# A change to a kernel

A Trainium2 kernel in raw Bass. Each change is traced through the code before it is run; then its result is given, and at the end why.

## The inputs

From the reference program:

~~~python
kernel_name = 'mk_adaln_attn_ffn_d1_seqx_r8_5d1dbd'
~~~

The reference program's inputs, by name, type and shape:

~~~text
x: float32 [64, 32, 512]
itok_B_0_15: int32 [64]
itok_B_9_3973: int32 [64]
L0_cond_weights: float32 [16, 32, 32]
L0_attn_Wqkv: float32 [512, 384]
L0_attn_bqkv: float32 [384]
L0_attn_Wo: float32 [128, 512]
L0_attn_bo: float32 [512]
L0_cond2_conv_w: float32 [1, 1, 5]
L0_ffn_weight: float32 [512, 512]
L0_ffn_bias: float32 [512]
~~~

## The kernel

This version passes the check below. Parts that the changes do not touch are left out, as marked.

~~~python
from contextlib import ExitStack
import concourse.bass as bass
from concourse import mybir
ALU = mybir.AluOpType
ACT = mybir.ActivationFunctionType
AX = mybir.AxisListType
F32 = mybir.dt.float32
F32R = mybir.dt.float32r
BF16 = mybir.dt.bfloat16
I32 = mybir.dt.int32
U32 = mybir.dt.uint32
P = 128
SUB = 2
PART_ROWS = (0, 32, 64)
AHEAD = 6
BLOCK = 32
E4M3_MAX = 448.0
E4M3_EMAX = 8
ROUND_GAIN = float(2 ** 20)
ROUND_FLOOR = 1.5 * 2.0 ** -6 * ROUND_GAIN
EXP_MASK = 0x7F800000
MANTISSA = 1 << 23
AMAX_FLOOR = 2.0 ** (E4M3_EMAX - 126)
# ... lines 24 to 37 left out
):
    B, C, T = x.shape
    D = wo.shape[0]
    N = ffn_w.shape[0]
    TAPS = conv_w.shape[2]
    JB = P // C
    TILES = B * C // P
    UNITS = TILES // SUB
    TC = T // P
    NB = T // BLOCK
    TOK = SUB * P
    WBLOCKS = N // TOK
    STEPS = UNITS + WBLOCKS
    QSCALE = float(D) ** -0.5
# ... lines 52 to 55 left out
    with ExitStack() as ctx:
        def sb(name, shape, dt):
            return ctx.enter_context(nc.sbuf_tensor(name, shape, dt))
        def pb(name, shape, dt):
            return ctx.enter_context(nc.psum_tensor(name, shape, dt))
        def sem(name):
            return ctx.enter_context(nc.semaphore(name))
# ... lines 63 to 76 left out
        bias_rows = sb("bias_rows", [P, N], BF16)
        ones = sb("ones", [P, P], BF16)
        ident = sb("ident", [P, P], BF16)
# ... lines 80 to 103 left out
        x2 = sb("x2", [P, 3, SUB, T], F32)
# ... lines 105 to 117 left out
        amax = sb("amax", [P, 2, SUB, NB], F32)
        amax_g = sb("amax_g", [P, SUB, NB], F32)
        amax_e = sb("amax_e", [P, SUB, NB], F32)
        scale = sb("scale", [P, 2, SUB, NB], F32)
# ... lines 122 to 124 left out
        h_mag = sb("h_mag", [P, 2, SUB, T], BF16)
        h_sum = sb("h_sum", [P, SUB, T], F32)
        h_round = sb("h_round", [P, SUB, T], BF16)
        h_clip = sb("h_clip", [P, 2, SUB, T], BF16)
        xq = sb("xq", [P, 2, SUB, T], BF16)
        xq_t = sb("xq_t", [P, 2, TC, TOK], BF16)
        ffn_out = sb("ffn_out", [P, SUB, N], BF16)
        result = sb("result", [P, SUB, T], F32)
        ps_mix = [pb(f"ps_mix{t}", [P, TC, P], F32) for t in range(SUB)]
# ... lines 134 to 140 left out
        ps_tr = pb("ps_tr", [P, TC, TOK], BF16)
        ps_ffn = pb("ps_ffn", [P, N], F32)
# ... lines 143 to 153 left out
        stored = [sem(f"stored{t}") for t in range(SUB)]
# ... lines 155 to 178 left out
        mix_f_done = sem("mix_f_done")
        xc_lo_done = sem("xc_lo_done")
        exp_done = sem("exp_done")
        wo_done = sem("wo_done")
        x2_done = sem("x2_done")
        ysum_done = sem("ysum_done")
        gate_exp_done = sem("gate_exp_done")
        ffn_done = sem("ffn_done")
        ffn_out_done = sem("ffn_out_done")
        result_done = sem("result_done")
        qk_done = sem("qk_done")
        v_done = sem("v_done")
        q_copied = sem("q_copied")
        k_copied = sem("k_copied")
        v_t_copied = sem("v_t_copied")
        v_turned = sem("v_turned")
        v_copied = sem("v_copied")
# ... lines 196 to 209 left out
        amax_done = sem("amax_done")
        amax_e_done = sem("amax_e_done")
        scale_done = sem("scale_done")
# ... lines 213 to 215 left out
        h_sum_done = sem("h_sum_done")
        h_round_done = sem("h_round_done")
        h_clip_done = sem("h_clip_done")
        xq_done = sem("xq_done")
        tr_done = sem("tr_done")
        xq_t_done = sem("xq_t_done")
        block = ctx.enter_context(nc.Block())
        def is_unit(u):
            return 0 <= u < UNITS
        def gather_mix_w(queue, u, t):
            i = SUB * u + t
            for j in range(JB):
                b = i * JB + j
                k = queue.value_load(cond_row[0:1, b:b + 1], min_val=0,
                                     max_val=cond_w.shape[0] - 1)
                queue.dma_start(mix_w[C * j:C * (j + 1), u, t, C * j:C * (j + 1)],
                                cond_w[bass.ds(k, 1)].rearrange("k c d -> (k c) d")) \
                    .then_inc(mix_w_loaded[i], 16)
        @block.sync
        def _(sp):
            def load_x(u, t):
                nc.sync.dma_start(x_sb[:, u, t, :], x_v[SUB * u + t]).then_inc(x_loaded[u], 16)
            def store(u):
                for t in range(SUB):
                    sp.wait_ge(result_done, SUB * u + t + 1)
                    nc.sync.dma_start(out_v[SUB * u + t], result[:, t, :]) \
                        .then_inc(stored[t], 16)
            nc.sync.dma_start(cond_row[:], condition.rearrange("(a b) -> a b", a=1)) \
                .then_inc(cond_loaded, 16)
            load_x(0, 0)
            load_x(0, 1)
            sp.wait_ge(cond_loaded, 16)
            sp.wait_ge(mix_w_zeroed, 1)
            gather_mix_w(nc.sync, 0, 0)
            for u in range(1, UNITS):
                nc.sync.dma_start(x_sb[:, u], x_v[SUB * u:SUB * (u + 1)].rearrange("i p t -> p i t")) \
                    .then_inc(x_loaded[u], 32)
                for t in range(SUB):
                    gather_mix_w(nc.sync, u, t)
                if u >= AHEAD:
                    store(u - AHEAD)
            for u in range(UNITS - AHEAD, UNITS):
                store(u)
            for t in range(SUB):
                sp.wait_ge(stored[t], 16 * UNITS)
        @block.gpsimd
        def _(pool):
            nc.gpsimd.dma_start(len_i[:], length.partition_broadcast(P)).then_inc(len_loaded, 16)
            nc.gpsimd.dma_start(taps[:], conv_w.rearrange("a b k -> (a b k)").partition_broadcast(P)) \
                .then_inc(taps_loaded, 16)
            nc.gpsimd.iota(diag_i[:], [[-1, P]], base=TAPS // 2, channel_multiplier=1) \
                .then_inc(iota_done, 1)
            nc.gpsimd.iota(pos_i[:], [[1, T]], channel_multiplier=0).then_inc(iota_done, 1)
            pool.wait_ge(cond_loaded, 16)
            pool.wait_ge(mix_w_zeroed, 1)
            gather_mix_w(nc.gpsimd, 0, 1)
            nc.gpsimd.memset(bias_rows[:], 0.0).then_inc(bias_rows_zeroed, 1)
            nc.gpsimd.memset(prob_t[:], 0.0).then_inc(prob_t_zeroed, 1)
            nc.gpsimd.memset(ones[:], 1.0).then_inc(ones_done, 1)
            def residual(u):
                pool.wait_ge(x_loaded[u], 32)
                if u == 0:
                    pool.wait_ge(bo_loaded, 16)
                if u >= 2:
                    pool.wait_ge(x2_done, SUB * (u - 1))
                nc.gpsimd.tensor_tensor(xb[:, u % 2], x_sb[:, u],
                                        bo_row[:].to_broadcast([P, SUB, T]), ALU.add) \
                    .then_inc(xb_done, 1)
            def split_mix_lo(u, t):
                if u >= 2 and t == 0:
                    pool.wait_ge(v_done, u - 1)
                pool.wait_ge(mix_f_done, SUB * u + t + 1)
                tok = slice(t * P, (t + 1) * P)
                nc.gpsimd.tensor_tensor(xc_lo[:, u % 2, :, tok], mix_f[:, u % 2, :, tok],
                                        xc_hi[:, u % 2, :, tok].bitcast(F32), ALU.subtract) \
                    .then_inc(xc_lo_done, 1)
            def dequantise(v):
                pool.wait_ge(h_clip_done, v + 1)
                pool.wait_ge(scale_done, v + 1)
                if v >= 2:
                    pool.wait_ge(tr_done, v - 1)
                nc.gpsimd.tensor_tensor(
                    xq[:, v % 2].rearrange("p t (n k) -> p (t n) k", k=BLOCK),
                    h_clip[:, v % 2].rearrange("p t (n k) -> p (t n) k", k=BLOCK),
                    scale[:, v % 2].rearrange("p t n -> p (t n)").unsqueeze(2)
                    .to_broadcast([P, SUB * NB, BLOCK]), ALU.mult).then_inc(xq_done, 1)
            def final_sum(u, t):
                pool.wait_ge(ffn_out_done, SUB * u + t + 1)
                pool.wait_ge(x2_done, SUB * u + t + 1)
                if u >= 1:
                    pool.wait_ge(stored[t], 16 * u)
                nc.gpsimd.tensor_tensor(result[:, t, :], ffn_out[:, t, :], x2[:, u % 3, t, :],
                                        ALU.add).then_inc(result_done, 1)
            pool.wait_ge(wqkv_hi_done, 1)
            nc.gpsimd.tensor_tensor(wqkv_lo[:], wqkv_f[:], wqkv_hi[:].bitcast(F32),
                                    ALU.subtract).then_inc(wqkv_lo_done, 1)
            split_mix_lo(0, 0)
            split_mix_lo(0, 1)
            pool.wait_ge(wo_hi_done, 1)
            nc.gpsimd.tensor_tensor(wo_lo[:], wo_f[:], wo_hi[:].bitcast(F32), ALU.subtract) \
                .then_inc(wo_lo_done, 1)
            dequantise(0)
            split_mix_lo(1, 0)
            split_mix_lo(1, 1)
            for s in range(STEPS):
                if is_unit(s):
                    residual(s)
                if is_unit(s - 2):
                    final_sum(s - 2, 0)
                if is_unit(s + 2):
                    split_mix_lo(s + 2, 0)
                if s + 1 < STEPS:
                    dequantise(s + 1)
                if is_unit(s + 2):
                    split_mix_lo(s + 2, 1)
                if is_unit(s - 2):
                    final_sum(s - 2, 1)
        @block.tensor
        def _(pe):
            def mix(u):
                for t in range(SUB):
                    pe.wait_ge(x_loaded[u], 32)
                    pe.wait_ge(mix_w_loaded[SUB * u + t], 16 * JB)
                    if u >= 1:
                        pe.wait_ge(mix_f_done, SUB * (u - 1) + t + 1)
                    for c in range(TC):
                        mm = nc.tensor.matmul(ps_mix[t][:, c, :], x_sb[:, u, t, c * P:(c + 1) * P],
                                              mix_w[:, u, t, :], start=True, stop=True)
                    mm.then_inc(mix_done, 1)
            def passes(u):
                hi, lo = xc_hi[:, u % 2], xc_lo[:, u % 2]
                return [(a, b, c) for a, b in ((wqkv_hi, hi), (wqkv_lo, hi), (wqkv_hi, lo))
                        for c in range(TC)]
            def project_qk(u, which, first=0, last=3):
                if which == 0 and first == 0:
                    if u == 0:
                        pe.wait_ge(wqkv_hi_done, 1)
                        pe.wait_ge(wqkv_lo_done, 1)
                    else:
                        pe.wait_ge(k_copied, u)
                    pe.wait_ge(xc_hi_done, SUB * (u + 1))
                steps = passes(u)
                for n in range(first * TC, last * TC):
                    w, xt, c = steps[n]
                    if n == 2 * TC and which == 0:
                        pe.wait_ge(xc_lo_done, SUB * (u + 1))
                    mm = nc.tensor.matmul(ps_qk[:, which, :], w[:, c, which * D:(which + 1) * D],
                                          xt[:, c, :], start=(n == 0), stop=(n == len(steps) - 1))
                if which == 1:
                    mm.then_inc(qk_done, 1)
            def project_v(u):
                if u >= 1:
                    pe.wait_ge(v_copied, u)
                steps = passes(u)
                for n, (w, xt, c) in enumerate(steps):
                    mm = nc.tensor.matmul(ps_v[:], w[:, c, 2 * D:3 * D], xt[:, c, :],
                                          start=(n == 0), stop=(n == len(steps) - 1))
                mm.then_inc(v_done, 1)
            def turn_v(u):
                if u == 0:
                    pe.wait_ge(ident_done, 2)
                pe.wait_ge(v_t_copied, u + 1)
                for t in range(SUB):
                    tok = slice(t * P, (t + 1) * P)
                    mm = nc.tensor.transpose(ps_v[:, tok], v_t[:, tok], ident_f[:])
                mm.then_inc(v_turned, 1)
            def scores(u):
                pe.wait_ge(q_copied, u + 1)
                pe.wait_ge(k_copied, u + 1)
                if u >= 1:
                    pe.wait_ge(o_hi_done, u)
                    pe.wait_ge(o_lo_done, u)
                for t in range(SUB):
                    for j in range(JB):
                        tok = slice(t * P + j * C, t * P + (j + 1) * C)
                        mm = nc.tensor.matmul(ps_s[j * C:(j + 1) * C, t, :], q_t[:, u % 2, tok],
                                              k_t[:, u % 2, tok], start=True, stop=True)
                mm.then_inc(scores_done, 1)
            def attend(u):
                pe.wait_ge(v_copied, u + 1)
                pe.wait_ge(prob_t_done, JB * (u + 1))
                pe.wait_ge(exp_done, SUB * (u + 1))
                for t in range(SUB):
                    mm = nc.tensor.matmul(ps_o[:, t * P:(t + 1) * P], v_sb[:, u % 2, t, :],
                                          prob_t[:, t, :], start=True, stop=True)
                mm.then_inc(pv_done, 1)
            def project_out(u, t):
                if u == 0 and t == 0:
                    pe.wait_ge(wo_hi_done, 1)
                    pe.wait_ge(wo_lo_done, 1)
                if t == 0:
                    pe.wait_ge(o_hi_done, u + 1)
                    pe.wait_ge(o_lo_done, u + 1)
                if t == 0 and u > 0:
                    pe.wait_ge(gate_exp_done, SUB * u)
                if t > 0:
                    pe.wait_ge(x2_done, SUB * u + t)
                tok = slice(t * P, (t + 1) * P)
                for n, (o, w) in enumerate(((o_hi, wo_hi), (o_hi, wo_lo), (o_lo, wo_hi))):
                    mm = nc.tensor.matmul(ps_wo[:], o[:, tok], w[:], start=(n == 0), stop=(n == 2))
                mm.then_inc(wo_done, 1)
            def convolve(u):
                if u == 0:
                    pe.wait_ge(band_done, 1)
                pe.wait_ge(ysum_done, SUB * (u + 1))
                nc.tensor.matmul(ps_conv, band[:], ysum[:], start=True, stop=True) \
                    .then_inc(conv_done, 1)
            def transpose(v):
                if v == 0:
                    pe.wait_ge(ident_done, 1)
                pe.wait_ge(xq_done, v + 1)
                if v >= 1:
                    pe.wait_ge(xq_t_done, v)
                for c in range(TC):
                    for t in range(SUB):
                        mm = nc.tensor.transpose(ps_tr[:, c, t * P:(t + 1) * P],
                                                 xq[:, v % 2, t, c * P:(c + 1) * P], ident[:])
                mm.then_inc(tr_done, 1)
            def ffn(u, t):
                if u == 0 and t == 0:
                    pe.wait_ge(bias_done, len(PART_ROWS))
                    pe.wait_ge(ones_done, 1)
                pe.wait_ge(xq_t_done, WBLOCKS + u + 1)
                if u > 0 or t > 0:
                    pe.wait_ge(ffn_out_done, SUB * u + t)
                nc.tensor.matmul(ps_ffn[:], ones[:], bias_rows[:], start=True, stop=False)
                for c in range(TC):
                    mm = nc.tensor.matmul(ps_ffn[:], xq_t[:, u % 2, c, t * P:(t + 1) * P],
                                          wq_t[:, c, :], start=False, stop=(c == TC - 1))
                mm.then_inc(ffn_done, 1)
            mix(0)
            project_qk(0, 0)
            project_qk(0, 1)
            mix(1)
            scores(0)
            project_v(0)
            for s in range(STEPS):
                transpose(s)
                if is_unit(s + 1):
                    project_qk(s + 1, 0, 0, 2)
                if is_unit(s):
                    turn_v(s)
                if is_unit(s + 1):
                    project_qk(s + 1, 0, 2, 3)
                if is_unit(s):
                    attend(s)
                if is_unit(s - 2):
                    ffn(s - 2, 0)
                if is_unit(s):
                    project_out(s, 0)
                if is_unit(s + 2):
                    mix(s + 2)
                if is_unit(s):
                    project_out(s, 1)
                if is_unit(s + 1):
                    project_qk(s + 1, 1)
                if is_unit(s - 2):
                    ffn(s - 2, 1)
                if is_unit(s):
                    convolve(s)
                if is_unit(s + 1):
                    scores(s + 1)
                if is_unit(s + 1):
                    project_v(s + 1)
        @block.scalar
        def _(act):
# ... lines 482 to 485 left out
            nc.scalar.dma_start(bqkv_sb[:], bqkv.rearrange("(k d) -> d k", d=D),
                                allow_slow_non_contiguous=True).then_inc(bqkv_loaded, 16)
            def late_loads():
                nc.scalar.dma_start(bias_row[:], ffn_b.partition_broadcast(P)) \
                    .then_inc(bias_loaded, 16)
                nc.scalar.dma_start(bo_row[:, 0, :], bo.partition_broadcast(P)) \
                    .then_inc(bo_loaded, 16)
                nc.scalar.dma_start(wo_f[:], wo).then_inc(wo_loaded, 16)
                nc.scalar.dma_start(ffn_w_f[:, SUB:2 * SUB],
                                    ffn_w[TOK:2 * TOK].rearrange("(n p) t -> p n t", p=P)) \
                    .then_inc(ffn_w_loaded[1], 16)
            def split_weights():
                act.wait_ge(wqkv_loaded, 16)
                nc.scalar.activation(wqkv_hi[:], wqkv_f[:], ACT.Copy).then_inc(wqkv_hi_done, 1)
                act.wait_ge(bqkv_loaded, 16)
                nc.scalar.mul(bq_scaled[:], bqkv_sb[:, 0:1], QSCALE).then_inc(bq_done, 1)
            def split_wo():
                act.wait_ge(wo_loaded, 16)
                nc.scalar.activation(wo_hi[:], wo_f[:], ACT.Copy).then_inc(wo_hi_done, 1)
            def exp_scores(u):
                act.wait_ge(negmax_done, u + 1)
                if u >= 1:
                    act.wait_ge(prob_n_done, u)
                for t in range(SUB):
                    nc.scalar.activation(prob[:, t, :], ps_s[:, t, :], ACT.Exp,
                                         bias=negmax[:, t:t + 1],
                                         accum_out=psum_row[:, t:t + 1]).then_inc(exp_done, 1)
            def copy_mix(u):
                if u >= 2:
                    act.wait_ge(v_done, u - 1)
                    act.wait_ge(xc_lo_done, SUB * (u - 1))
                for t in range(SUB):
                    act.wait_ge(mix_done, SUB * u + t + 1)
                    tok = slice(t * P, (t + 1) * P)
                    nc.scalar.activation(xc_hi[:, u % 2, :, tok], ps_mix[t][:], ACT.Copy) \
                        .then_inc(xc_hi_done, 1)
                    nc.scalar.activation(mix_f[:, u % 2, :, tok], ps_mix[t][:], ACT.Copy) \
                        .then_inc(mix_f_done, 1)
            def magnitude(v):
                if v >= 2:
                    act.wait_ge(h_round_done, v - 1)
                for t in range(SUB):
                    act.wait_ge(h_done, SUB * v + t + 1)
                    nc.scalar.activation(h_mag[:, v % 2, t, :], h[:, v % 2, t, :], ACT.Abs,
                                         scale=ROUND_GAIN).then_inc(h_mag_done, 1)
            def copy_o_hi(u):
                act.wait_ge(pv_done, u + 1)
                if u >= 1:
                    act.wait_ge(wo_done, SUB * u)
                nc.scalar.activation(o_hi[:], ps_o, ACT.Copy).then_inc(o_hi_done, 1)
            def copy_qk(u):
                act.wait_ge(qk_done, u + 1)
                if u == 0:
                    act.wait_ge(bq_done, 1)
                if u >= 2:
                    act.wait_ge(scores_done, u - 1)
                nc.scalar.activation(q_t[:, u % 2], ps_qk[:, 0, :], ACT.Identity,
                                     bias=bq_scaled[:], scale=QSCALE).then_inc(q_copied, 1)
                nc.scalar.activation(k_t[:, u % 2], ps_qk[:, 1, :], ACT.Identity,
                                     bias=bqkv_sb[:, 1:2]).then_inc(k_copied, 1)
            def copy_v_t(u):
                act.wait_ge(v_done, u + 1)
                if u >= 1:
                    act.wait_ge(v_turned, u)
                nc.scalar.activation(v_t[:], ps_v[:], ACT.Identity, bias=bqkv_sb[:, 2:3]) \
                    .then_inc(v_t_copied, 1)
            def copy_v(u):
                act.wait_ge(v_turned, u + 1)
                if u >= 2:
                    act.wait_ge(pv_done, u - 1)
                nc.scalar.activation(v_sb[:, u % 2], ps_v[:].rearrange("p (t d) -> p t d", t=SUB),
                                     ACT.Copy).then_inc(v_copied, 1)
            def exp_gate(u):
                act.wait_ge(conv_done, u + 1)
                if u == 0:
                    act.wait_ge(neg_len_done, 1)
                if u >= 2:
                    act.wait_ge(gate_den_done, u - 1)
                for t in range(SUB):
                    i = SUB * u + t
                    nc.scalar.activation(eg[:, u % 2, t:t + 1], ps_conv[:, t:t + 1], ACT.Exp,
                                         scale=neg_len_inv[:, i:i + 1]).then_inc(gate_exp_done, 1)
            def copy_transposed(v):
                act.wait_ge(tr_done, v + 1)
                if v >= WBLOCKS + 2:
                    act.wait_ge(ffn_done, SUB * (v - WBLOCKS - 1))
                dst = wq_t[:, :, v * TOK:(v + 1) * TOK] if v < WBLOCKS else xq_t[:, v % 2]
                nc.scalar.activation(dst, ps_tr[:], ACT.Copy).then_inc(xq_t_done, 1)
            def copy_ffn(u, t):
                act.wait_ge(ffn_done, SUB * u + t + 1)
                if u >= 1:
                    act.wait_ge(result_done, SUB * (u - 1) + t + 1)
                nc.scalar.activation(ffn_out[:, t, :], ps_ffn[:], ACT.Copy).then_inc(ffn_out_done, 1)
            split_weights()
            late_loads()
            copy_mix(0)
            magnitude(0)
            split_wo()
            copy_qk(0)
            copy_mix(1)
            exp_scores(0)
            copy_v_t(0)
            for s in range(STEPS):
                copy_transposed(s)
                if is_unit(s):
                    copy_v(s)
                    copy_o_hi(s)
                if s + 1 < STEPS:
                    magnitude(s + 1)
                if is_unit(s - 2):
                    copy_ffn(s - 2, 0)
                if is_unit(s + 2):
                    copy_mix(s + 2)
                if is_unit(s + 1):
                    copy_qk(s + 1)
                if is_unit(s - 2):
                    copy_ffn(s - 2, 1)
                if is_unit(s):
                    exp_gate(s)
                if is_unit(s + 1):
                    exp_scores(s + 1)
                if is_unit(s + 1):
                    copy_v_t(s + 1)
        @block.vector
        def _(dve):
            def iotas():
                dve.wait_ge(iota_done, 2)
                nc.vector.tensor_copy(pos_f[:], pos_i[:]).then_inc(iota_f_done, 1)
                nc.vector.tensor_copy(diag_f[:], diag_i[:]).then_inc(iota_f_done, 1)
                dve.wait_ge(iota_f_done, 2)
                nc.vector.tensor_scalar(ident[:], diag_f[:], float(TAPS // 2), None, ALU.is_equal) \
                    .then_inc(ident_done, 1)
                nc.vector.tensor_scalar(ident_f[:], diag_f[:], float(TAPS // 2), None,
                                        ALU.is_equal).then_inc(ident_done, 1)
            def lengths():
                dve.wait_ge(len_loaded, 16)
                for j in range(JB):
                    p = slice(j * C, (j + 1) * C)
                    nc.vector.tensor_copy(len_f[p, :],
                                          len_i[p, :].rearrange("p (i j) -> p i j", j=JB)[:, :, j]) \
                        .then_inc(len_f_done, 1)
                dve.wait_ge(len_f_done, JB)
                nc.vector.reciprocal(len_inv[:], len_f[:]).then_inc(len_inv_done, 1)
                dve.wait_ge(len_inv_done, 1)
                nc.vector.tensor_scalar(neg_len_inv[:], len_inv[:], -1.0, None, ALU.mult) \
                    .then_inc(neg_len_done, 1)
            def band_matrix():
                nc.vector.memset(same[:], 0.0).then_inc(same_zeroed, 1)
                dve.wait_ge(same_zeroed, 1)
                for j in range(JB):
                    p = slice(j * C, (j + 1) * C)
                    nc.vector.memset(same[p, p], 1.0).then_inc(same_done, 1)
                dve.wait_ge(taps_loaded, 16)
                for k in range(TAPS):
                    nc.vector.tensor_scalar(band_k[:, k, :], diag_f[:], float(k), taps[:, k:k + 1],
                                            ALU.is_equal, ALU.mult).then_inc(band_parts, 1)
                dve.wait_ge(band_parts, TAPS)
                dve.wait_ge(same_done, JB)
                for k in range(1, TAPS):
                    if k >= 2:
                        dve.wait_ge(band_sums, k - 1)
                    nc.vector.tensor_tensor(band_k[:, 0, :], band_k[:, 0, :], band_k[:, k, :],
                                            ALU.add).then_inc(band_sums, 1)
                dve.wait_ge(band_sums, TAPS - 1)
                nc.vector.tensor_tensor(band[:], band_k[:, 0, :], same[:], ALU.mult) \
                    .then_inc(band_done, 1)
            def split_bias():
                dve.wait_ge(bias_loaded, 16)
                dve.wait_ge(bias_rows_zeroed, 1)
                rest = bias_row
                n = 0
                for k, row in enumerate(PART_ROWS):
                    if k < 2:
                        nc.vector.tensor_copy(bias_part[:, k, :], rest[:]).then_inc(bias_chain, 1)
                        n += 1
                        dve.wait_ge(bias_chain, n)
                        nc.vector.tensor_tensor(bias_rest[:, k, :], rest[:], bias_part[:, k, :],
                                                ALU.subtract).then_inc(bias_chain, 1)
                        n += 1
                        nc.vector.tensor_copy(bias_rows[row:row + 1, :],
                                              bias_part[row:row + 1, k, :]).then_inc(bias_done, 1)
                        dve.wait_ge(bias_chain, n)
                        rest = bias_rest[:, k, :]
                    else:
                        nc.vector.tensor_copy(bias_rows[row:row + 1, :], rest[row:row + 1, :]) \
                            .then_inc(bias_done, 1)
            def score_max(u):
                dve.wait_ge(scores_done, u + 1)
                if u >= 1:
                    dve.wait_ge(exp_done, SUB * u)
                nc.vector.tensor_reduce(negmax[:], ps_s, AX.X, ALU.max, negate=True) \
                    .then_inc(negmax_done, 1)
            def softmax_steps(u):
# ... lines 679 to 682 left out
                nc.vector.tensor_tensor(prob_n[:], prob[:],
                                        prob_inv[:].unsqueeze(2).to_broadcast([P, SUB, C]),
                                        ALU.mult).then_inc(prob_n_done, 1)
                yield
                dve.wait_ge(prob_n_done, u + 1)
# ... lines 688 to 694 left out
            def copy_o_lo(u):
                dve.wait_ge(o_hi_done, u + 1)
                nc.vector.tensor_tensor(o_lo[:], ps_o, o_hi[:].bitcast(F32), ALU.subtract) \
                    .then_inc(o_lo_done, 1)
            def residual_sum(u, t):
                if t == 0:
                    dve.wait_ge(xb_done, u + 1)
                if u >= 3:
                    dve.wait_ge(result_done, SUB * (u - 3) + t + 1)
                dve.wait_ge(wo_done, SUB * u + t + 1)
                nc.vector.tensor_tensor(x2[:, u % 3, t, :], ps_wo[:], xb[:, u % 2, t, :],
                                        ALU.add).then_inc(x2_done, 1)
            def masked_sums(u):
                if u >= 1:
                    dve.wait_ge(conv_done, u)
                for t in range(SUB):
                    i = SUB * u + t
                    dve.wait_ge(x2_done, i + 1)
                    nc.vector.scalar_tensor_tensor(out=masked[:, t, :], in0=pos_f[:],
                                                   scalar=len_f[:, i:i + 1], in1=x2[:, u % 3, t, :],
                                                   op0=ALU.is_lt, op1=ALU.mult,
                                                   accum_out=ysum[:, t:t + 1]) \
                        .then_inc(ysum_done, 1)
            def block_max(v):
                if v < WBLOCKS:
                    dve.wait_ge(ffn_w_loaded[v], 16)
                    src = ffn_w_f[:, SUB * v:SUB * (v + 1)]
                else:
                    dve.wait_ge(x2_done, SUB * (v - WBLOCKS + 1))
                    src = x2[:, (v - WBLOCKS) % 3]
                nc.vector.tensor_reduce(amax[:, v % 2].rearrange("p t n -> p (t n)"),
                                        src.rearrange("p t (n k) -> p (t n) k", k=BLOCK),
                                        AX.X, ALU.max, apply_absolute_value=True) \
                    .then_inc(amax_done, 1)
            def gate_steps(v):
                u = v - WBLOCKS
                top = amax[:, v % 2]
                if v >= WBLOCKS:
                    g = gate[:].unsqueeze(2).to_broadcast([P, SUB, NB])
                    dve.wait_ge(gate_exp_done, SUB * (u + 1))
                    nc.vector.tensor_scalar(gate_den[:], eg[:, u % 2], 1.0, None, ALU.add) \
                        .then_inc(gate_den_done, 1)
                    yield
                    dve.wait_ge(gate_den_done, u + 1)
                    nc.vector.reciprocal(gate[:], gate_den[:]).then_inc(gate_done, 1)
                    yield
                    dve.wait_ge(gate_done, u + 1)
                    dve.wait_ge(amax_done, v + 1)
                    nc.vector.tensor_tensor(amax_g[:], top, g, ALU.mult).then_inc(amax_g_done, 1)
                    yield
                    dve.wait_ge(amax_g_done, u + 1)
                    top = amax_g[:]
                dve.wait_ge(amax_done, v + 1)
                nc.vector.tensor_scalar(amax_e[:].bitcast(U32), top.bitcast(U32), EXP_MASK, None,
                                        ALU.bitwise_and).then_inc(amax_e_done, 1)
                yield
                dve.wait_ge(amax_e_done, v + 1)
                if v >= 2:
                    dve.wait_ge(xq_done, v - 1)
                nc.vector.tensor_scalar(scale[:, v % 2], amax_e[:], AMAX_FLOOR,
                                        2.0 ** -E4M3_EMAX, ALU.max, ALU.mult) \
                    .then_inc(scale_done, 1)
                yield
                dve.wait_ge(scale_done, v + 1)
                nc.vector.tensor_scalar(inv[:].bitcast(I32), scale[:, v % 2].bitcast(I32), -1.0,
                                        float(254 * MANTISSA), ALU.mult, ALU.add) \
                    .then_inc(inv_done, 1)
                yield
                dve.wait_ge(inv_done, v + 1)
                if v >= WBLOCKS:
                    nc.vector.tensor_tensor(inv_g[:], inv[:], g, ALU.mult).then_inc(inv_g_done, 1)
                    yield
                    dve.wait_ge(inv_g_done, u + 1)
            def scaled(v):
                src = ffn_w_f[:, SUB * v:SUB * (v + 1)] if v < WBLOCKS else x2[:, (v - WBLOCKS) % 3]
                by = inv if v < WBLOCKS else inv_g
                for t in range(SUB):
                    nc.vector.tensor_tensor(
                        h[:, v % 2, t, :].rearrange("p (n k) -> p n k", k=BLOCK),
                        src[:, t, :].rearrange("p (n k) -> p n k", k=BLOCK),
                        by[:, t, :].unsqueeze(2).to_broadcast([P, NB, BLOCK]), ALU.mult) \
                        .then_inc(h_done, 1)
            def round_sum(v):
                for t in range(SUB):
                    dve.wait_ge(h_mag_done, SUB * v + t + 1)
                    nc.vector.scalar_tensor_tensor(out=h_sum[:, t, :], in0=h_mag[:, v % 2, t, :],
                                                   scalar=ROUND_FLOOR, in1=h[:, v % 2, t, :],
                                                   op0=ALU.max, op1=ALU.add) \
                        .then_inc(h_sum_done, 1)
            def round_back(v):
                dve.wait_ge(h_sum_done, SUB * (v + 1))
                nc.vector.scalar_tensor_tensor(out=h_round[:], in0=h_mag[:, v % 2],
                                               scalar=ROUND_FLOOR, in1=h_sum[:],
                                               op0=ALU.max, op1=ALU.subtract) \
                    .then_inc(h_round_done, 1)
                dve.wait_ge(h_round_done, v + 1)
                if v >= 2:
                    dve.wait_ge(xq_done, v - 1)
                nc.vector.tensor_scalar(h_clip[:, v % 2], h_round[:], E4M3_MAX, -E4M3_MAX,
                                        ALU.min, ALU.max).then_inc(h_clip_done, 1)
            nc.vector.memset(mix_w[:], 0.0).then_inc(mix_w_zeroed, 1)
            iotas()
            lengths()
            def drained(steps):
                for _ in steps:
                    pass
            block_max(0)
            drained(gate_steps(0))
            scaled(0)
            band_matrix()
            round_sum(0)
            round_back(0)
            block_max(1)
            split_bias()
            score_max(0)
            for s in range(STEPS):
                small = [gate_steps(s + 1)] if s + 1 < STEPS else []
                small += [softmax_steps(s)] if is_unit(s) else []
                while small:
                    small = [c for c in small if next(c, 0) is None]
                if s + 1 < STEPS:
                    scaled(s + 1)
                if is_unit(s):
                    copy_o_lo(s)
                if s + 1 < STEPS:
                    round_sum(s + 1)
                if is_unit(s):
                    residual_sum(s, 0)
                if s + 1 < STEPS:
                    round_back(s + 1)
                if is_unit(s):
                    residual_sum(s, 1)
                    masked_sums(s)
                    block_max(s + WBLOCKS)
                if is_unit(s + 1):
                    score_max(s + 1)
_INS = ['x', 'itok_B_0_15', 'itok_B_9_3973', 'L0_cond_weights', 'L0_attn_Wqkv', 'L0_attn_bqkv', 'L0_attn_Wo',
        'L0_attn_bo', 'L0_cond2_conv_w', 'L0_ffn_weight', 'L0_ffn_bias']
_OUTS = [((64, 32, 512), 'float32')]
def kernel(**inputs):
    import numpy as _np
    import concourse.bacc as _bacc
    from concourse import mybir as _mybir
# ... lines 838 to 840 left out
    for name in _INS:
        a = _np.ascontiguousarray(inputs[name])
        arrays[f"in_{name}_dram"] = a
        args.append(nc.dram_tensor(f"in_{name}_dram", a.shape, _mybir.dt.from_np(a.dtype), kind="ExternalInput").ap())
    for i, (shape, dtype) in enumerate(_OUTS):
        dt = _mybir.dt.from_np(_np.dtype(dtype))
        args.append(nc.dram_tensor(f"out_{i}_dram", shape, dt, kind="ExternalOutput").ap())
# ... lines 848 to 852 left out
~~~

## The check

Each version is built for the chip and then run in the instruction-level simulator with its race detector on. The run must end, and the outputs must be finite and agree with the reference within bounds. A version can fail by a data race, a semaphore race, a deadlock, NaN or inf, wrong values, a read of memory that it has not written, or a refusal by the build. The simulator fills memory that was never written with NaN and refuses most reads of bytes that still belong to an earlier tile.

## Change 1, to the kernel above

~~~diff
--- before.py
+++ after.py
@@ -12,7 +12,7 @@
 P = 128
 SUB = 2
 PART_ROWS = (0, 32, 64)
-AHEAD = 6
+AHEAD = 5
 BLOCK = 32
 E4M3_MAX = 448.0
 E4M3_EMAX = 8
@@ -186,6 +186,7 @@
         ffn_done = sem("ffn_done")
         ffn_out_done = sem("ffn_out_done")
         result_done = sem("result_done")
+        last_result_done = sem("last_result_done")
         qk_done = sem("qk_done")
         v_done = sem("v_done")
         q_copied = sem("q_copied")
@@ -222,6 +223,28 @@
         block = ctx.enter_context(nc.Block())
         def is_unit(u):
             return 0 <= u < UNITS
+        def ffn_bank(u, t):
+            return ps_ffn[:] if u < UNITS - 2 or t == 0 else \
+                ps_mix[u - (UNITS - 2)][:].rearrange("p c k -> p (c k)")
+        def dequantise(engine, v, t0=0, t1=SUB):
+            engine.wait_ge(h_clip_done, SUB * v + t1)
+            engine.wait_ge(scale_done, v + 1)
+            if v >= 2:
+                engine.wait_ge(tr_done, SUB * (v - 1))
+            engine.tensor_tensor(
+                xq[:, v % 2, t0:t1].rearrange("p t (n k) -> p (t n) k", k=BLOCK),
+                h_clip[:, v % 2, t0:t1].rearrange("p t (n k) -> p (t n) k", k=BLOCK),
+                scale[:, v % 2, t0:t1].rearrange("p t n -> p (t n)").unsqueeze(2)
+                .to_broadcast([P, (t1 - t0) * NB, BLOCK]), ALU.mult) \
+                .then_inc(xq_done, t1 - t0)
+        def final_sum(engine, u, t):
+            engine.wait_ge(ffn_out_done, SUB * u + t + 1)
+            engine.wait_ge(x2_done, SUB * u + t + 1)
+            if u >= 1:
+                engine.wait_ge(stored[t], 16 * u)
+            engine.tensor_tensor(result[:, t, :], ffn_out[:, t, :], x2[:, u % 3, t, :],
+                                 ALU.add) \
+                .then_inc(result_done if u < UNITS - 1 else last_result_done, 1)
         def gather_mix_w(queue, u, t):
             i = SUB * u + t
             for j in range(JB):
@@ -237,7 +260,10 @@
                 nc.sync.dma_start(x_sb[:, u, t, :], x_v[SUB * u + t]).then_inc(x_loaded[u], 16)
             def store(u):
                 for t in range(SUB):
-                    sp.wait_ge(result_done, SUB * u + t + 1)
+                    if u < UNITS - 1:
+                        sp.wait_ge(result_done, SUB * u + t + 1)
+                    else:
+                        sp.wait_ge(last_result_done, t + 1)
                     nc.sync.dma_start(out_v[SUB * u + t], result[:, t, :]) \
                         .then_inc(stored[t], 16)
             nc.sync.dma_start(cond_row[:], condition.rearrange("(a b) -> a b", a=1)) \
@@ -289,23 +315,6 @@
                 nc.gpsimd.tensor_tensor(xc_lo[:, u % 2, :, tok], mix_f[:, u % 2, :, tok],
                                         xc_hi[:, u % 2, :, tok].bitcast(F32), ALU.subtract) \
                     .then_inc(xc_lo_done, 1)
-            def dequantise(v):
-                pool.wait_ge(h_clip_done, v + 1)
-                pool.wait_ge(scale_done, v + 1)
-                if v >= 2:
-                    pool.wait_ge(tr_done, v - 1)
-                nc.gpsimd.tensor_tensor(
-                    xq[:, v % 2].rearrange("p t (n k) -> p (t n) k", k=BLOCK),
-                    h_clip[:, v % 2].rearrange("p t (n k) -> p (t n) k", k=BLOCK),
-                    scale[:, v % 2].rearrange("p t n -> p (t n)").unsqueeze(2)
-                    .to_broadcast([P, SUB * NB, BLOCK]), ALU.mult).then_inc(xq_done, 1)
-            def final_sum(u, t):
-                pool.wait_ge(ffn_out_done, SUB * u + t + 1)
-                pool.wait_ge(x2_done, SUB * u + t + 1)
-                if u >= 1:
-                    pool.wait_ge(stored[t], 16 * u)
-                nc.gpsimd.tensor_tensor(result[:, t, :], ffn_out[:, t, :], x2[:, u % 3, t, :],
-                                        ALU.add).then_inc(result_done, 1)
             pool.wait_ge(wqkv_hi_done, 1)
             nc.gpsimd.tensor_tensor(wqkv_lo[:], wqkv_f[:], wqkv_hi[:].bitcast(F32),
                                     ALU.subtract).then_inc(wqkv_lo_done, 1)
@@ -314,22 +323,22 @@
             pool.wait_ge(wo_hi_done, 1)
             nc.gpsimd.tensor_tensor(wo_lo[:], wo_f[:], wo_hi[:].bitcast(F32), ALU.subtract) \
                 .then_inc(wo_lo_done, 1)
-            dequantise(0)
+            dequantise(nc.gpsimd, 0)
             split_mix_lo(1, 0)
             split_mix_lo(1, 1)
             for s in range(STEPS):
                 if is_unit(s):
                     residual(s)
-                if is_unit(s - 2):
-                    final_sum(s - 2, 0)
+                if is_unit(s - 2) and s < STEPS - 1:
+                    final_sum(nc.gpsimd, s - 2, 0)
                 if is_unit(s + 2):
                     split_mix_lo(s + 2, 0)
-                if s + 1 < STEPS:
-                    dequantise(s + 1)
+                if s + 1 < STEPS - 1:
+                    dequantise(nc.gpsimd, s + 1)
                 if is_unit(s + 2):
                     split_mix_lo(s + 2, 1)
-                if is_unit(s - 2):
-                    final_sum(s - 2, 1)
+                if is_unit(s - 2) and s < STEPS - 1:
+                    final_sum(nc.gpsimd, s - 2, 1)
         @block.tensor
         def _(pe):
             def mix(u):
@@ -420,27 +429,31 @@
                 pe.wait_ge(ysum_done, SUB * (u + 1))
                 nc.tensor.matmul(ps_conv, band[:], ysum[:], start=True, stop=True) \
                     .then_inc(conv_done, 1)
-            def transpose(v):
+            def transpose(v, t):
                 if v == 0:
                     pe.wait_ge(ident_done, 1)
-                pe.wait_ge(xq_done, v + 1)
-                if v >= 1:
-                    pe.wait_ge(xq_t_done, v)
+                pe.wait_ge(xq_done, SUB * v + t + 1)
+                if v >= 1 and t == 0:
+                    pe.wait_ge(xq_t_done, SUB * v)
                 for c in range(TC):
-                    for t in range(SUB):
-                        mm = nc.tensor.transpose(ps_tr[:, c, t * P:(t + 1) * P],
-                                                 xq[:, v % 2, t, c * P:(c + 1) * P], ident[:])
+                    mm = nc.tensor.transpose(ps_tr[:, c, t * P:(t + 1) * P],
+                                             xq[:, v % 2, t, c * P:(c + 1) * P], ident[:])
                 mm.then_inc(tr_done, 1)
             def ffn(u, t):
                 if u == 0 and t == 0:
                     pe.wait_ge(bias_done, len(PART_ROWS))
                     pe.wait_ge(ones_done, 1)
-                pe.wait_ge(xq_t_done, WBLOCKS + u + 1)
-                if u > 0 or t > 0:
+                pe.wait_ge(xq_t_done, SUB * (WBLOCKS + u) + t + 1)
+                bank = ffn_bank(u, t)
+                if u >= UNITS - 2 and t > 0:
+                    pe.wait_ge(mix_f_done, TILES)
+                elif u == UNITS - 1:
+                    pe.wait_ge(ffn_out_done, SUB * u - 1)
+                elif u > 0 or t > 0:
                     pe.wait_ge(ffn_out_done, SUB * u + t)
-                nc.tensor.matmul(ps_ffn[:], ones[:], bias_rows[:], start=True, stop=False)
+                nc.tensor.matmul(bank, ones[:], bias_rows[:], start=True, stop=False)
                 for c in range(TC):
-                    mm = nc.tensor.matmul(ps_ffn[:], xq_t[:, u % 2, c, t * P:(t + 1) * P],
+                    mm = nc.tensor.matmul(bank, xq_t[:, u % 2, c, t * P:(t + 1) * P],
                                           wq_t[:, c, :], start=False, stop=(c == TC - 1))
                 mm.then_inc(ffn_done, 1)
             mix(0)
@@ -450,7 +463,8 @@
             scores(0)
             project_v(0)
             for s in range(STEPS):
-                transpose(s)
+                for t in range(SUB if s < STEPS - 1 else 0):
+                    transpose(s, t)
                 if is_unit(s + 1):
                     project_qk(s + 1, 0, 0, 2)
                 if is_unit(s):
@@ -459,6 +473,8 @@
                     project_qk(s + 1, 0, 2, 3)
                 if is_unit(s):
                     attend(s)
+                if s == STEPS - 1:
+                    transpose(s, 0)
                 if is_unit(s - 2):
                     ffn(s - 2, 0)
                 if is_unit(s):
@@ -469,6 +485,8 @@
                     project_out(s, 1)
                 if is_unit(s + 1):
                     project_qk(s + 1, 1)
+                if s == STEPS - 1:
+                    transpose(s, 1)
                 if is_unit(s - 2):
                     ffn(s - 2, 1)
                 if is_unit(s):
@@ -523,7 +541,7 @@
                         .then_inc(mix_f_done, 1)
             def magnitude(v):
                 if v >= 2:
-                    act.wait_ge(h_round_done, v - 1)
+                    act.wait_ge(h_round_done, SUB * (v - 1))
                 for t in range(SUB):
                     act.wait_ge(h_done, SUB * v + t + 1)
                     nc.scalar.activation(h_mag[:, v % 2, t, :], h[:, v % 2, t, :], ACT.Abs,
@@ -565,17 +583,19 @@
                     i = SUB * u + t
                     nc.scalar.activation(eg[:, u % 2, t:t + 1], ps_conv[:, t:t + 1], ACT.Exp,
                                          scale=neg_len_inv[:, i:i + 1]).then_inc(gate_exp_done, 1)
-            def copy_transposed(v):
-                act.wait_ge(tr_done, v + 1)
+            def copy_transposed(v, t0=0, t1=SUB):
+                act.wait_ge(tr_done, SUB * v + t1)
                 if v >= WBLOCKS + 2:
                     act.wait_ge(ffn_done, SUB * (v - WBLOCKS - 1))
                 dst = wq_t[:, :, v * TOK:(v + 1) * TOK] if v < WBLOCKS else xq_t[:, v % 2]
-                nc.scalar.activation(dst, ps_tr[:], ACT.Copy).then_inc(xq_t_done, 1)
+                cols = slice(t0 * P, t1 * P)
+                nc.scalar.activation(dst[:, :, cols], ps_tr[:, :, cols], ACT.Copy) \
+                    .then_inc(xq_t_done, t1 - t0)
             def copy_ffn(u, t):
                 act.wait_ge(ffn_done, SUB * u + t + 1)
                 if u >= 1:
                     act.wait_ge(result_done, SUB * (u - 1) + t + 1)
-                nc.scalar.activation(ffn_out[:, t, :], ps_ffn[:], ACT.Copy).then_inc(ffn_out_done, 1)
+                nc.scalar.activation(ffn_out[:, t, :], ffn_bank(u, t), ACT.Copy).then_inc(ffn_out_done, 1)
             split_weights()
             late_loads()
             copy_mix(0)
@@ -586,18 +606,21 @@
             exp_scores(0)
             copy_v_t(0)
             for s in range(STEPS):
-                copy_transposed(s)
+                copy_transposed(s, 0, SUB if s < STEPS - 1 else 1)
                 if is_unit(s):
                     copy_v(s)
                     copy_o_hi(s)
                 if s + 1 < STEPS:
                     magnitude(s + 1)
-                if is_unit(s - 2):
+                if is_unit(s - 2) and s < STEPS - 1:
                     copy_ffn(s - 2, 0)
                 if is_unit(s + 2):
                     copy_mix(s + 2)
                 if is_unit(s + 1):
                     copy_qk(s + 1)
+                if s == STEPS - 1:
+                    copy_transposed(s, 1, SUB)
+                    copy_ffn(s - 2, 0)
                 if is_unit(s - 2):
                     copy_ffn(s - 2, 1)
                 if is_unit(s):
@@ -715,15 +738,15 @@
                                                    op0=ALU.is_lt, op1=ALU.mult,
                                                    accum_out=ysum[:, t:t + 1]) \
                         .then_inc(ysum_done, 1)
-            def block_max(v):
+            def block_max(v, t):
                 if v < WBLOCKS:
                     dve.wait_ge(ffn_w_loaded[v], 16)
                     src = ffn_w_f[:, SUB * v:SUB * (v + 1)]
                 else:
-                    dve.wait_ge(x2_done, SUB * (v - WBLOCKS + 1))
+                    dve.wait_ge(x2_done, SUB * (v - WBLOCKS) + t + 1)
                     src = x2[:, (v - WBLOCKS) % 3]
-                nc.vector.tensor_reduce(amax[:, v % 2].rearrange("p t n -> p (t n)"),
-                                        src.rearrange("p t (n k) -> p (t n) k", k=BLOCK),
+                nc.vector.tensor_reduce(amax[:, v % 2, t, :],
+                                        src[:, t, :].rearrange("p (n k) -> p n k", k=BLOCK),
                                         AX.X, ALU.max, apply_absolute_value=True) \
                     .then_inc(amax_done, 1)
             def gate_steps(v):
@@ -739,18 +762,18 @@
                     nc.vector.reciprocal(gate[:], gate_den[:]).then_inc(gate_done, 1)
                     yield
                     dve.wait_ge(gate_done, u + 1)
-                    dve.wait_ge(amax_done, v + 1)
+                    dve.wait_ge(amax_done, SUB * (v + 1))
                     nc.vector.tensor_tensor(amax_g[:], top, g, ALU.mult).then_inc(amax_g_done, 1)
                     yield
                     dve.wait_ge(amax_g_done, u + 1)
                     top = amax_g[:]
-                dve.wait_ge(amax_done, v + 1)
+                dve.wait_ge(amax_done, SUB * (v + 1))
                 nc.vector.tensor_scalar(amax_e[:].bitcast(U32), top.bitcast(U32), EXP_MASK, None,
                                         ALU.bitwise_and).then_inc(amax_e_done, 1)
                 yield
                 dve.wait_ge(amax_e_done, v + 1)
                 if v >= 2:
-                    dve.wait_ge(xq_done, v - 1)
+                    dve.wait_ge(xq_done, SUB * (v - 1))
                 nc.vector.tensor_scalar(scale[:, v % 2], amax_e[:], AMAX_FLOOR,
                                         2.0 ** -E4M3_EMAX, ALU.max, ALU.mult) \
                     .then_inc(scale_done, 1)
@@ -781,30 +804,33 @@
                                                    scalar=ROUND_FLOOR, in1=h[:, v % 2, t, :],
                                                    op0=ALU.max, op1=ALU.add) \
                         .then_inc(h_sum_done, 1)
-            def round_back(v):
-                dve.wait_ge(h_sum_done, SUB * (v + 1))
-                nc.vector.scalar_tensor_tensor(out=h_round[:], in0=h_mag[:, v % 2],
-                                               scalar=ROUND_FLOOR, in1=h_sum[:],
+            def round_back(v, t0=0, t1=SUB):
+                dve.wait_ge(h_sum_done, SUB * v + t1)
+                nc.vector.scalar_tensor_tensor(out=h_round[:, t0:t1], in0=h_mag[:, v % 2, t0:t1],
+                                               scalar=ROUND_FLOOR, in1=h_sum[:, t0:t1],
                                                op0=ALU.max, op1=ALU.subtract) \
-                    .then_inc(h_round_done, 1)
-                dve.wait_ge(h_round_done, v + 1)
+                    .then_inc(h_round_done, t1 - t0)
+                dve.wait_ge(h_round_done, SUB * v + t1)
                 if v >= 2:
-                    dve.wait_ge(xq_done, v - 1)
-                nc.vector.tensor_scalar(h_clip[:, v % 2], h_round[:], E4M3_MAX, -E4M3_MAX,
-                                        ALU.min, ALU.max).then_inc(h_clip_done, 1)
+                    dve.wait_ge(xq_done, SUB * (v - 1))
+                nc.vector.tensor_scalar(h_clip[:, v % 2, t0:t1], h_round[:, t0:t1], E4M3_MAX,
+                                        -E4M3_MAX, ALU.min, ALU.max) \
+                    .then_inc(h_clip_done, t1 - t0)
             nc.vector.memset(mix_w[:], 0.0).then_inc(mix_w_zeroed, 1)
             iotas()
             lengths()
             def drained(steps):
                 for _ in steps:
                     pass
-            block_max(0)
+            block_max(0, 0)
+            block_max(0, 1)
             drained(gate_steps(0))
             scaled(0)
             band_matrix()
             round_sum(0)
             round_back(0)
-            block_max(1)
+            block_max(1, 0)
+            block_max(1, 1)
             split_bias()
             score_max(0)
             for s in range(STEPS):
@@ -820,14 +846,24 @@
                     round_sum(s + 1)
                 if is_unit(s):
                     residual_sum(s, 0)
-                if s + 1 < STEPS:
+                if s + 1 < STEPS - 1:
                     round_back(s + 1)
+                elif s + 1 == STEPS - 1:
+                    for t in range(SUB):
+                        round_back(s + 1, t, t + 1)
+                        if t == 0:
+                            dve.wait_ge(xq_done, SUB * (s + 1))
+                        dequantise(nc.vector, s + 1, t, t + 1)
                 if is_unit(s):
                     residual_sum(s, 1)
                     masked_sums(s)
-                    block_max(s + WBLOCKS)
+                    block_max(s + WBLOCKS, 0)
                 if is_unit(s + 1):
                     score_max(s + 1)
+                if is_unit(s):
+                    block_max(s + WBLOCKS, 1)
+            for t in range(SUB):
+                final_sum(nc.vector, UNITS - 1, t)
 _INS = ['x', 'itok_B_0_15', 'itok_B_9_3973', 'L0_cond_weights', 'L0_attn_Wqkv', 'L0_attn_bqkv', 'L0_attn_Wo',
         'L0_attn_bo', 'L0_cond2_conv_w', 'L0_ffn_weight', 'L0_ffn_bias']
 _OUTS = [((64, 32, 512), 'float32')]
~~~

### Trace

1. Hunks in order.
   - `AHEAD` becomes 5, which moves the SP stores.
   - `last_result_done` is a new semaphore.
   - `ffn_bank` sends some FFN tiles to `ps_mix`. `dequantise` and `final_sum` now take an engine.
   - `store` splits its wait for the last unit.
   - Pool loses dequantise(9) and final_sum(7).
   - `transpose` goes per tile, so `tr_done` and `xq_t_done` count tiles. `ffn` gets new waits and a new bank.
   - The PE order of step 9 changes.
   - `magnitude` rescales its wait on `h_round_done`.
   - `copy_transposed` takes a tile range, and the ACT order of step 9 changes.
   - `block_max` goes per tile (`amax`, `amax_done`).
   - `round_back` takes a range (`h_round_done`, `h_clip_done`).
   - DVE gets dequantise(9), a later second `block_max`, and final_sum(7).

2. Sizes. The output is (64, 32, 512), so with B=64, C=32, T=512: JB=4, TILES=16, UNITS=8, TC=4, NB=16, TOK=256. `ffn_out` (width N) is added to `x2` (width T), so N=512, WBLOCKS=2, STEPS=10. `ps_tr` is 4·256·2 = 2048 bytes, one bank. `ps_mix[t]` is 4·128·4 = 2048 bytes, also one bank.

3. `AHEAD = 5`. Can SP block before a load that its own store needs? SP loads unit 5, then runs store(0), then loads units 6 and 7 around store(1). store(0) needs final_sum(0), which Pool runs at s=2; its neighbours there need mix(4), whose x came earlier. mix(6) runs at PE s=4. store(1) needs s=3, and mix(7) runs at s=5. The tail `range(3, 8)` covers units 3 to 7, so every unit is stored once and no cycle forms.

4. `xq_done`. Pool adds 2 for each v=0..8, reaching 18; DVE adds 1 twice for v=9. Could a Pool and a DVE increment mix under one wait? DVE executes `dve.wait_ge(xq_done, SUB * (s + 1))` with s=8, so 18, before its first increment. All Pool increments have then landed. PE waits 17 and 18 for v=8, then 19 and 20 for v=9, and each threshold has one source. `gate_steps(9)` and `round_back(9)` wait 16, which is v=7 complete. No ambiguity remains.

5. Compute increments of 2, as in `.then_inc(xq_done, t1 - t0)`. The Trainium skill's overview says compute semaphores increment by 1, against 16 for DMA. Whether a builder check rejects 2 on an engine instruction is not shown by the printed code. As arithmetic, a jump from 16 to 18 meets the waits for 17 and 18 only after both tiles are written. This stays a small residual risk of refusal.

6. DVE dequantise(9, t). Its reads of `h_clip` follow a wait for 19, then 20, on `h_clip_done`, and `scale` follows `scale_done >= 10`. Its write to `xq[:, 1]` must come after transpose(7): `tr_done >= SUB * 8 = 16` is exactly tiles (0,0) to (7,1). The operands are SBUF on full partitions with one start quadrant, which VectorE accepts. DVE waiting for Pool's v=8 is no cycle: Pool runs that at s=7, after DVE's round_back(8) at s=7.

7. `round_back(v, t0, t1)`. For v=9, t=0 it waits `h_sum_done >= 19`, which round_sum's first tile supplies. The clip waits `h_round_done >= 19`, since eighteen counts come from v=0..8. `magnitude(9)` waits `h_round_done >= 16`, so round_back(7) has finished reading the same `h_mag` slot. The scaling agrees.

8. `ps_tr` at the last step. copy_transposed(9, 0, 1) reads columns 0..127 while transpose(9, 1) writes 128..255 of the same bank, and `transpose` waits on `xq_t_done` only when `t == 0`. The Trainium skill's PSUM page makes such an overlap a collision even at disjoint columns. Does anything order them? PE order at s=9 is transpose(9,0), ffn(7,0), transpose(9,1). ffn(7,0) executes `pe.wait_ge(xq_t_done, SUB * (WBLOCKS + u) + t + 1)` = 19. The count stands at 18 after v=8, so 19 is precisely the completion of that ACT read. PE then issues the second transpose, so the overlap is excluded. For s<9 ACT waits for both tiles, and the next first tile waits `SUB * v`.

9. Step 9 for deadlock. ffn(7,0) also waits `ffn_out_done >= 13`, which copy_ffn(6,0) gives at ACT s=8. ACT at s=9 runs copy_transposed(9,0), copy_transposed(9,1), copy_ffn(7,0), copy_ffn(7,1). The second needs `tr_done >= 20`; PE reaches it after ffn(7,0), which needs only 19. ffn(7,1) needs `xq_t_done >= 20`, which that copy supplies. copy_ffn(7,·) waits `result_done` 13 and 14, from Pool's final_sum(6) at s=8. The chain advances.

10. `ffn_bank`. ffn(6,1) goes to `ps_mix[0]`, ffn(7,1) to `ps_mix[1]`. Their last readers are copy_mix(7), and PE waits `mix_f_done >= TILES` = 16. The preceding `xc_hi` read sits ahead on ACT, whose queue is strict FIFO; `mix(u)` relies on the same signal. ps_ffn: ffn(7,0) overwrites ffn(6,0)'s data after count 13, copy_ffn(6,0), while copy_ffn(6,1) reads another bank. Each group begins with `start=True` on a whole 512-column bank, so the accumulation bits are cleared. copy_ffn calls the same `ffn_bank(u, t)`, and `ffn_done` still rises in issue order.

11. `xq_t` reuse. copy_transposed(9, …) waits `ffn_done >= 12`, so unit 5, the earlier user of slot 1, is complete. For v=8 the wait is 10, unit 4. Slot parity u%2 equals v%2 because WBLOCKS is 2.

12. Per-tile `block_max`. Unit tile t waits `x2_done >= SUB * u + t + 1`, and gate_steps(v) waits `SUB * (v + 1)` on `amax_done`. At step s, block_max(s+2,1) follows score_max(s+1). Could score_max wait on it? scores(s+1) depends on convolve(s), hence masked_sums(s), and on the earlier ACT copies, none of which needs `amax`. At s=7 both tiles of v=9 still run, ahead of gate_steps(9) at s=8. The slot's earlier reader, gate_steps(s), ended with its `amax_e_done` wait on DVE.

13. final_sum(7, t) on DVE. It waits `ffn_out_done` 15 and 16, `x2_done` 15 and 16, and `stored[t] >= 112`. Seven stores of each tile make 112, each after Pool wrote `result`, so both the old write and the DMA read are ordered. x2 slot 1 holds unit 7. `result_done` ends at 14 from Pool alone; the largest waits on it are 14. SP's final pair uses `last_result_done` 1 and 2, all DVE.

14. Omitted lines: `kernel` and `softmax_steps` are partly left out, and nothing in the diff touches those parts. The new names `dequantise` and `final_sum` are in the enclosing scope, and the old Pool definitions are gone.

15. Weighing. No ordering fault appeared; every rescaled count agrees. The riskiest new access is transpose(9,1) writing the bank that copy_transposed(9,0,1) reads, closed by ffn(7,0)'s wait for `xq_t_done` 19 between the two transposes. What remains is the engine increment of 2 and unseen builder checks. The forecast is a pass.

Verdict before the run: it passes the check (chance of passing: 88 in 100).

### Result

The version passed the check.

## Why change 1 passed

A near version failed with a semaphore race:

~~~text
SemaphoreRace: DVE (I-3014) increments semaphore 169:result_done from 14 to 15 and is not ordered after SP (I-931)'s wait for it >= 14, which can be met by Pool (I-1157) (incremented it to 14) and also by this update: on hardware the wait may pass after either.
~~~

From that version to this one:

~~~diff
--- before.py
+++ after.py
@@ -187,4 +187,5 @@
         ffn_out_done = sem("ffn_out_done")
         result_done = sem("result_done")
+        last_result_done = sem("last_result_done")
         qk_done = sem("qk_done")
         v_done = sem("v_done")
@@ -243,5 +244,6 @@
                 engine.wait_ge(stored[t], 16 * u)
             engine.tensor_tensor(result[:, t, :], ffn_out[:, t, :], x2[:, u % 3, t, :],
-                                 ALU.add).then_inc(result_done, 1)
+                                 ALU.add) \
+                .then_inc(result_done if u < UNITS - 1 else last_result_done, 1)
         def gather_mix_w(queue, u, t):
             i = SUB * u + t
@@ -259,5 +261,8 @@
             def store(u):
                 for t in range(SUB):
-                    sp.wait_ge(result_done, SUB * u + t + 1)
+                    if u < UNITS - 1:
+                        sp.wait_ge(result_done, SUB * u + t + 1)
+                    else:
+                        sp.wait_ge(last_result_done, t + 1)
                     nc.sync.dma_start(out_v[SUB * u + t], result[:, t, :]) \
                         .then_inc(stored[t], 16)
@@ -847,4 +852,6 @@
                     for t in range(SUB):
                         round_back(s + 1, t, t + 1)
+                        if t == 0:
+                            dve.wait_ge(xq_done, SUB * (s + 1))
                         dequantise(nc.vector, s + 1, t, t + 1)
                 if is_unit(s):
~~~

The change hands the last `final_sum` and `dequantise` from Pool to DVE. Engines are unsynchronized, so the rule is that an increment which a wait did not count, and which could also meet it in place of a counted one, must be ordered after that wait or after the increments that the wait counted.

It could most easily have broken at `result_done`. `final_sum(nc.vector, 7, 0)` waits `ffn_out_done >= 15`, `x2_done >= 15` and `stored[0] >= 112`. Through `copy_ffn(7, 0)` and the store of tile (6,0), that proves only `result_done >= 13`. Nothing orders it after Pool's `final_sum(6, 1)`, which makes 14.

In the near version both engines incremented `result_done`, so DVE's update could meet SP's wait for 14, which guards the store of `result[:, 1, :]`. The message names this pair: DVE 14 to 15, Pool to 14.

Here `.then_inc(result_done if u < UNITS - 1 else last_result_done, 1)` leaves `result_done` to Pool, ending at 14. SP's last stores use `sp.wait_ge(last_result_done, t + 1)`, fed by DVE alone.

`xq_done` still has two incrementers. `dve.wait_ge(xq_done, SUB * (s + 1))` with s=8 waits for 18, all of Pool's increments, before DVE adds its first. The near version lacks that line; a failure from it alone is not run.

On a chip. No chip run of this version is shown, and a pass in the simulator leaves that open.

The trace in hindsight. The forecast was right. Step 13 decided it, with "`result_done` ends at 14 from Pool alone": seven units of two tiles make 14, and DVE's pair goes to `last_result_done`. Step 4 closes the sibling risk at 18. Step 12 is false in "none of which needs `amax`": ahead of `copy_qk(s+1)`, ACT runs `magnitude(s+1)`, whose `h_done` comes from `scaled(s+1)` after `gate_steps(s+1)` read `amax`. What is true is that none needs block s+2's, so no cycle forms and the closing stands. Step 5's doubt, left as a guess, is settled for build and simulator: engine increments of 2 were accepted. No step rests on left-out lines; step 14 only names them.

To carry over. When the last iteration of a job moves to another engine, list every semaphore it increments: give it a semaphore of its own, or make the new engine wait for the old engine's final count before its first increment, or order each of its increments after the waits that did not count it.
